# A change to a kernel

A Trainium2 kernel in raw Bass. Each change is traced through the code before it is run; then its result is given, and at the end why.

## The inputs

From the reference program:

~~~python
kernel_name = 'mk_adj_resnorm_d4_adj_256_d4dc5c'
~~~

The reference program's inputs, by name, type and shape:

~~~text
x: float32 [4096, 256]
adj: float32 [4096, 4096]
L0_gnn_Wqkv: float32 [256, 768]
L0_gnn_bqkv: float32 [768]
L0_gnn_Wout: float32 [256, 256]
L0_gnn_bout: float32 [256]
L0_gnn_graph_bias: float32 [1, 1, 1]
L1_gnn_W: float32 [256, 256]
L1_gnn_a: float32 [512]
L2_gnn_W: float32 [256, 256]
L2_gnn_b: float32 [256]
L3_gnn_W: float32 [256, 256]
~~~

## The kernel

This version passes the check below. Parts that the changes do not touch are left out, as marked.

~~~python
from contextlib import ExitStack
import concourse.bass as bass
from concourse import mybir
F32 = mybir.dt.float32
F32R = mybir.dt.float32r
BF16 = mybir.dt.bfloat16
ALU = mybir.AluOpType
ACT = mybir.ActivationFunctionType
AX = mybir.AxisListType
P = 128
N = 4096
D = 256
H = 4
HD = D // H
NT = N // P
DH = D // P
BANK = 512
# ... lines 18 to 31 left out
def first_and_rest(eng, count, body):
    body(0)
    with eng.Fori(1, count) as i:
        body(i)
class Space:
    def __init__(self, nc, ctx, phase):
        self.nc, self.ctx, self.phase = nc, ctx, phase
    def sb(self, name, shape, dtype=F32):
        return self.ctx.enter_context(self.nc.sbuf_tensor(f"{self.phase}_{name}", shape, dtype))
    def ps(self, name, shape=(P, BANK)):
        return self.ctx.enter_context(self.nc.psum_tensor(f"{self.phase}_{name}", list(shape), F32))
    def sem(self, name):
        return self.nc.alloc_semaphore(f"{self.phase}_{name}")
# ... lines 45 to 51 left out
class LayerNorm:
# ... lines 53 to 84 left out
    def normalise(self, dve, y, turn):
        dve.wait_ge(self.rstd_done, turn + 1)
        for t in range(self.tiles):
            dve.tensor_scalar(y[:, t, :], y[:, t, :], self.mean_var[:, t, 0:1], self.rstd[:, t:t + 1],
                              ALU.subtract, ALU.mult).then_inc(self.norm_done, 1)
# ... lines 90 to 95 left out
def layer0_attention(nc, shared, x, adj, Wqkv, bqkv, Wout, bout, graph_bias, v_heads, value_stored, x1, x1_stored, adjT):
    CT = 2
    CN = CT * P
    CHUNKS = N // CN
    PIECE = 1024
    PIECES = N // PIECE
    BEATS = CT * PIECES
    GROUP = NT // BEATS
# ... lines 104 to 107 left out
    HALF_TILES = NT // 2
    PT_SLOTS = 4
# ... lines 110 to 116 left out
    RUNS = N // RUN
# ... lines 118 to 126 left out
    BLOCK = BLOCK_TILES * P
    LATE_BLOCKS = 8
    SET_BLOCKS = N // P
    ROW_BLOCKS = SET_BLOCKS - LATE_BLOCKS
    WHOLE_SETS = 2
    BLOCKS = WHOLE_SETS * LATE_BLOCKS + NT // BLOCK_TILES * ROW_BLOCKS
    BLOCK_PLACES = 4
# ... lines 134 to 142 left out
    CHUNK_BLOCKS = sum(BLOCKS_AT.values())
# ... lines 144 to 146 left out
    with ExitStack() as ctx:
        sp = Space(nc, ctx, "at")
        kT = sp.sb("kT", [P, H, N], F32R)
        masked = sp.sb("masked", [P, MASKS, HALF], BF16)
        probs = sp.sb("probs", [P, BLOCK_PLACES * BLOCK + PLACES * CT * PIECE])
        bias = sp.sb("bias", [P, CT, N])
# ... lines 153 to 158 left out
        values = sp.sb("values", [P, TWINS, NT // TWINS, HD])
        pT = sp.sb("pT", [P, PT_SLOTS, GROUP * CN])
# ... lines 161 to 172 left out
        first = probs[:, 0:BLOCK_PLACES * BLOCK + 3 * CT * PIECE]
# ... lines 174 to 176 left out
        def in_first(at, *dims):
# ... lines 178 to 181 left out
            return first[:, at:at + size].rearrange(f"p ({' '.join(names)}) -> p {' '.join(names)}",
# ... lines 183 to 188 left out
        bk = first[:, 7680:7682]
        v_out = pT[:, 0:2, :].rearrange("p k (t d) -> p k t d", t=RUN_TILES)
# ... lines 191 to 221 left out
        pT_ready = sp.sem("pT_ready")
# ... lines 223 to 241 left out
        def half_at(c, i, e):
            t, pp = piece_at(i)
            g = 2 * i + e if c == 0 else 2 * BEATS + 2 * (len(NARROW) * (c - 1) + NARROW.index(i)) + e
# ... lines 245 to 247 left out
        def x_loads(c, first):
            return 16 * (2 * c + 1) if c == 0 or not first else 16 * 2 * c
# ... lines 250 to 253 left out
        def blocks_in(c, side, r):
            before = sum(n for slot, n in BLOCKS_AT.items() if slot < (side, r))
            first = CHUNK_BLOCKS * c + before
            return [b for b in range(first, first + BLOCKS_AT.get((side, r), 0)) if b < BLOCKS]
# ... lines 258 to 273 left out
        def halves(e):
            return slice(e * HD, (e + 1) * HD), slice((1 - e) * HD, (2 - e) * HD)
# ... lines 276 to 279 left out
        def sync_program(sync, early):
# ... lines 281 to 297 left out
            def store_block(b):
# ... lines 299 to 301 left out
                for g in range(SQUARES):
                    at = g * BLOCK_TILES * SQUARE
                    sync.dma_start(to[:, rows * (N // SET) + n * P // SET, k:k + BLOCK_KEYS, at:at + BLOCK_TILES * SQUARE],
# ... lines 305 to 349 left out
            def body(c, last):
                for h, half, side, j0 in sides():
                    for r in range(SIDE):
# ... lines 353 to 355 left out
                        elif side:
                            store_turned(c, side - 1, SIDE - 1)
                        elif c:
                            store_turned(c - 1, SIDES - 1, SIDE - 1)
                        if last:
                            early(sync, at)
# ... lines 362 to 400 left out
        def tensor_program(pe, early):
# ... lines 402 to 439 left out
            def make_scores(c, h, i, place=score_bank, unread=0, turned_out=0):
# ... lines 441 to 446 left out
                if turned_out:
                    pe.wait_ge(pT_ready, turned_out)
                else:
                    wait(pe, score_read, BEATS * u + i - unread)
                for bank in range(PIECE // BANK):
                    at = slice(bank * BANK, (bank + 1) * BANK)
                    col = pp * PIECE + bank * BANK
                    for part in range(2):
                        last = pe.matmul(place[:, at], q[:, q_place(h), part, t * P:(t + 1) * P],
                                         kT[:, h, col:col + BANK], start=part == 0, stop=part == 1)
                last.then_inc(score_made, 1)
            def turn_probs(s, j, place, place_read, place_copied):
                wait(pe, score_read, min(place_read, BEATS * UNITS))
                wait(pe, pT_ready, place_copied)
# ... lines 461 to 468 left out
            def aggregate(c, h, q):
# ... lines 470 to 473 left out
                pe.wait_ge(pT_ready, BEATS * s + 2 * (q + 1))
                for a in range(2 * GROUP):
                    side, slot = a % 2, (2 * q + a // GROUP) % PT_SLOTS
                    last = pe.matmul(o_bank[side * HD:(side + 1) * HD, 0:CN], values[:, q, a, :],
                                     pT[:, slot, a % GROUP * CN:(a % GROUP + 1) * CN], start=q == 0 and a < 2,
# ... lines 479 to 541 left out
            early(pe)
            pe.wait_ge(acc_ready, UNITS - 1)
            project(UNITS - 1, H - 1)
        def scalar_program(act):
            def keep_run(u):
                act.wait_ge(run_turned, u + 1)
                wait(act, value_made, 2 * (u - 1))
                act.activation(run_xT[:, u % 2, :], turn_bank[0][:], ACT.Copy).then_inc(run_kept, 1)
            def keep_keys(u, pair):
                act.wait_ge(key_made, 2 * u + pair + 1)
                for e in range(2):
                    rows = slice(e * HD, (e + 1) * HD)
# ... lines 554 to 556 left out
            def keep_xT(c):
                act.wait_ge(x_turned, c + 1)
                wait(act, q_made, H // 2 * c)
                act.activation(xT[:].rearrange("p a n -> p (a n)"), mixed_bank[:], ACT.Copy).then_inc(xT_ready, 1)
# ... lines 561 to 578 left out
            def keep_pT(s, j, place, first):
                act.wait_ge(turned, BEATS * s + j + 1)
                wait(act, aggregated, TWINS * s + j // 2 - 1)
                if first and j < 2:
                    for k in range(2):
                        act.wait_ge(value_stored[k], 16 * H * RUNS // 2)
                act.activation(pT[:, j % PT_SLOTS, :], place[:], ACT.Copy).then_inc(pT_ready, 1)
            def keep_oT(s):
                act.wait_ge(aggregated, TWINS * (s + 1))
                wait(act, projected, s)
                act.activation(oT[:], o_bank[:, 0:CN], ACT.Copy).then_inc(oT_ready, 1)
# ... lines 590 to 635 left out
        def vector_program(dve, early):
            def split_keys(u, pair):
                dve.wait_ge(key_hi, H * u + 2 * (pair + 1))
                for e in range(2):
                    rows, others = slice(e * HD, (e + 1) * HD), slice((1 - e) * HD, (2 - e) * HD)
                    at = slice(u * RUN, (u + 1) * RUN)
                    dve.scalar_tensor_tensor(out=kT[others, 2 * pair + e, at],
                                             in0=turn_bank[1][rows, pair * BANK:(pair + 1) * BANK],
                                             scalar=bk[rows, pair:pair + 1], in1=kT[rows, 2 * pair + e, at].bitcast(F32),
                                             op0=ALU.add, op1=ALU.subtract).then_inc(key_lo, 1)
# ... lines 646 to 681 left out
            def finish_q(c, h, e):
# ... lines 683 to 686 left out
                dve.scalar_tensor_tensor(out=q[rows, place, 1, :], in0=mixed_bank[rows, 0:CN], scalar=bias_row,
                                         in1=q[rows, place, 0, :].bitcast(F32), op0=ALU.add, op1=ALU.subtract)
                dve.tensor_scalar(q[others, place, 0, :], mixed_bank[rows, 0:CN], bias_row, None, ALU.add)\
                   .then_inc(q_lo, 1)
            def read_scores(c, h, i, place=score_bank):
# ... lines 692 to 699 left out
                elif h == 0:
                    dve.wait_ge(mask_used, half_at(c, i, 1)[0] + 1)
                at = slice(pp * PIECE, (pp + 1) * PIECE)
# ... lines 703 to 761 left out
            def body(c, last):
                for h, half, side, j0 in sides():
# ... lines 764 to 767 left out
                    for r in range(SIDE):
# ... lines 769 to 794 left out
                        if last:
                            early(dve, SIDE * side + r)
# ... lines 797 to 803 left out
def graph_layers(nc, shared, x1, adj, W1, a1, W2, b2, W3, x2, x3, out, adjT, x2_stored, x3_stored, out_stored):
    CT = 4
    CN = CT * P
    CHUNKS = N // CN
    PAIRS = NT // 2
    QUARTERS = 4
    QC = N // QUARTERS
    QP = PAIRS // QUARTERS
    ITEMS = QUARTERS * CT
    ALL = ITEMS * CHUNKS
    LEAD = ITEMS + CT
# ... lines 815 to 817 left out
    SQUARE = 32
    SQUARES = P // SQUARE
    PT_RING = 2
    KEPT = 4
    SETS = NT // KEPT
    RUNS = 2 * CHUNKS
    Y_LOAD = 5
    XS_RING = 4
    BLOCK_KEYS = P // SQUARE
    LATE_BLOCKS = 8
# ... lines 828 to 833 stand in the diff
    stored = [x2_stored, x3_stored, out_stored]
    def in_order(layer, c, k, t_first):
        if layer == 0:
            return t_first[:, c * CT + k, :]
        rows = (x2, x3)[layer - 1].rearrange("(s k q j) d -> s k j q d", k=KEPT, q=SQUARES, j=SQUARE)
        return rows[c, k]
    def parts_of(layer):
        return KEPT if layer < 2 else 1
    with ExitStack() as ctx:
# ... lines 843 to 858 stand in the diff
                size *= dim
            names = "abcd"[:len(dims)]
            sizes = {name: dim for name, dim in zip(names, dims)}
            return tensor[:, at:at + size].rearrange(f"p ({' '.join(names)}) -> p {' '.join(names)}", **sizes)
        weight = view(weights, 0, 2, QUARTERS, CT, QC)
# ... lines 864 to 869 stand in the diff
        turned_squares = early[:, 4096:4096 + 2 * CN].rearrange("p (b k t i) -> p b k t i", b=2, k=BLOCK_KEYS, t=CT)
        v_xT = view(weights, HALF_BIG + 3 * CT * QC, XT_RING, DH * CN)
        w_rows = view(dst_row, 3 * D, DH, D)
        a_rows = view(dst_row, (3 + DH) * D, 2, D)
        junk = dst_row[:, 7 * D:8 * D]
        wa_wide = view(dst_row, N - DH * P, DH, P)
        wa_dst = dst_row[:, N - DH * P - DH:N - DH * P]
        wa_src = dst_row[:, N - DH * P - 2 * DH:N - DH * P - DH]
        first_rows = view(dst_row, N - DH * P - 2 * DH - DVE_ROWS, DVE_ROWS // CT, CT)
# ... lines 879 to 885 stand in the diff
        row_sum = sp.sb("row_sum", [P, NT])
        no_row = sp.sb("no_row", [P, NT])
        row_safe = sp.sb("row_safe", [P, NT])
        half_power = sp.sb("half_power", [P, NT])
        inv_deg = [sp.sb(f"inv_deg{i}", [P, NT]) for i in (2, 3)]
        row_scale = [sp.sb(f"row_scale{i}", [P, NT]) for i in (2, 3)]
        max_part = sp.sb("max_part", [P, CT, QUARTERS + 1])
        max_dst = sp.sb("max_dst", [P, CT])
        max_sum = sp.sb("max_sum", [P, CT])
        max_leaky = sp.sb("max_leaky", [P, CT])
        shift = sp.sb("shift", [P, CT])
        sum_part = sp.sb("sum_part", [P, CT, QUARTERS])
# ... lines 898 to 901 left out
        pair_bank = [quad[:, 2 * i:2 * i + 2, :].rearrange("p a b -> p (a b)") for i in range(2)]
        four = sp.ps("four", (P, CT, BANK))
        upper = [four[:, i, :] for i in range(CT)]
        out_bank1 = [[upper[0], upper[1]], [upper[2], upper[3]]]
# ... lines 906 to 909 left out
        weights_loaded, w_in_loaded, late_loaded = sp.sem("weights_loaded"), sp.sem("w_in_loaded"), sp.sem("late_loaded")
# ... lines 911 to 915 left out
        wh_made, wh_kept, wh_read = sp.sem("wh_made"), sp.sem("wh_kept"), sp.sem("wh_read")
        dst_made, dst_ready = sp.sem("dst_made"), sp.sem("dst_ready")
        adj_loaded = [sp.sem(f"adj_loaded{i}") for i in range(2 * QUARTERS)]
        row_added, row_added_dve, row_steps = sp.sem("row_added"), sp.sem("row_added_dve"), sp.sem("row_steps")
        degree_steps = sp.sem("degree_steps")
        masked_dve, masked_pool = sp.sem("masked_dve"), sp.sem("masked_pool")
        edges_dve, edges_pool = sp.sem("edges_dve"), sp.sem("edges_pool")
        max_read, max_steps, shift_ready = sp.sem("max_read"), sp.sem("max_steps"), sp.sem("shift_ready")
        logit_ready, weight_ready = sp.sem("logit_ready"), sp.sem("weight_ready")
        sum_ready, inv_ready = sp.sem("sum_ready"), sp.sem("inv_ready")
        turned1, pT_ready, multiplied1 = sp.sem("turned1"), sp.sem("pT_ready"), sp.sem("multiplied1")
        out_back = sp.sem("out_back")
        tiles_loaded = [sp.sem(f"tiles_loaded{n}") for n in range(SETS)]
# ... lines 929 to 934 stand in the diff
        rows_hi_ready, rows_lo_ready = sp.sem("rows_hi_ready"), sp.sem("rows_lo_ready")
# ... lines 936 to 941 stand in the diff
            return e // ITEMS, e % ITEMS // CT, e % CT
        def by_pool(e):
            return e % 2 == 1 and e > DVE_ROWS and e != ITEMS - 1
        def corner_of(e):
            c, n, t = item(e)
            return c * CN % QC + t * P if n == c * CN // QC else None
        def masks_of(pool, e):
            return sum(by_pool(k) == pool for k in range(e + 1))
        def corners_of(pool, e):
# ... lines 951 to 989 left out
        def rows_at(r, pair):
            table = {0: LATE_TILES_2, CHUNKS - 1: TILES_IN_2, CHUNKS: LATE_TILES_3}.get(r, {})
            return [NT * (r > 0) + m for m in table.get(pair, ())]
        def load_x(sync, first, last, loaded):
            sync.wait_ge(shared.x1_stored, 16 * (last // 2))
            sync.dma_start(x_tile(first, last - first), old_tiles[0][:, first:last, :]).then_inc(v_loaded[loaded], 16)
        def load_first_adj(sync, n):
            sync.dma_start(weight[:, 0, n, :, :], adj_tiles[:, 0:CT, n * QC:(n + 1) * QC]).then_inc(adj_loaded[n], 16)
        def load_second_adj(sync, n):
            sync.dma_start(weight[:, 1, n, :, :], adj_tiles[:, CT:2 * CT, n * QC:(n + 1) * QC])\
                .then_inc(adj_loaded[QUARTERS + n], 16)
        def early_sync(sync, at):
# ... lines 1002 to 1013 left out
            if at == 25:
                sync.wait_ge(shared.turned, shared.turned_but_one)
                load_x(sync, 16, 30, 1)
                load_first_adj(sync, 3)
                for stored, blocks in zip(shared.block_stored, shared.blocks_stored):
                    sync.wait_ge(stored, blocks)
                load_second_adj(sync, 0)
            if at == 28:
                sync.wait_ge(shared.aggregated, shared.quarters - 2)
# ... lines 1023 to 1031 stand in the diff
                b = LATE_BLOCKS * (c + 1 - WHOLE_SETS) + k
                n = N // P - LATE_BLOCKS + k
                sync.wait_ge(late_turned, b + 1)
                to = adjT.rearrange("j (s k r) -> j s k r", k=CN // SQUARE, r=CN)
                at = n * BLOCK_KEYS % (CN // SQUARE)
                for g in range(SQUARES):
                    rows = slice(g * CT * SQUARE, (g + 1) * CT * SQUARE)
                    sync.dma_start(to[:, (c + 1) * (N // CN) + n * P // CN, at:at + BLOCK_KEYS, rows],
                                   turned_squares[g * SQUARE:(g + 1) * SQUARE, b % 2, :, :, :].rearrange("j k t i -> j k (t i)"))\
                        .then_inc(late_stored[b % 2], 16)
# ... lines 1042 to 1047 stand in the diff
                for q in range(SQUARES):
                    sync.dma_start(tiles[q * SQUARE:(q + 1) * SQUARE, n, :], kept[q, :, SETS * (r % CHUNKS) + n, :])\
                        .then_inc(tiles_loaded[n], 16)
            def load_y(layer, c):
                if layer == 0 and c == 0:
                    sync.wait_ge(turned1, 1)
                elif c == 0:
                    sync.wait_ge(stored[layer - 1], 16 * KEPT * CHUNKS)
                else:
                    sync.wait_ge(stored[layer], 16 * parts_of(layer) * c)
                for k in range(KEPT):
                    to = y[:, k, :] if layer == 0 else y[k * SQUARE:(k + 1) * SQUARE, :, :]
                    sync.dma_start(to, in_order(layer, c, k, old_tiles[layer])).then_inc(y_loaded, 16)
            def load_row_tile(layer, m):
                k = NT * (layer - 1) + m
                wait(sync, rows_lo_ready, k - XS_RING + 1)
                sync.wait_ge(stored[layer - 1], 16 * KEPT * (m // CT + 1))
                sync.dma_start(xs[:, k % XS_RING, :], old_tiles[layer][:, m, :]).then_inc(xs_loaded[k % XS_RING], 16)
            sync.wait_ge(shared.aggregated, shared.quarters)
            sync.dma_start(w_in, w2_rows).then_inc(w_in_loaded, 16)
            sync.wait_ge(shared.turned, shared.beats)
            load_adj(1, 2)
# ... lines 1070 to 1076 stand in the diff
                    if n == QUARTERS - 1:
                        load_y(0, c)
                    if c + 2 < CHUNKS:
                        load_adj(c + 2, n)
                    if n == 0 and c + 1 >= WHOLE_SETS:
                        for k in range(LATE_BLOCKS):
                            store_late(c, k)
            for stored_late in late_stored:
                sync.wait_ge(stored_late, 16 * SQUARES * LATE_BLOCKS * (CHUNKS - WHOLE_SETS) // 2)
            for m in range(13):
                load_row_tile(1, m)
            load_set(0, 0)
            load_set(0, 1)
            for m in range(13, 24):
                load_row_tile(1, m)
            load_set(0, 2)
            load_set(0, 3)
            for m in range(24, 28):
                load_row_tile(1, m)
# ... lines 1096 to 1101 stand in the diff
                    if c == 0 and n == Y_LOAD - 1:
                        for m in range(28, 32):
                            load_row_tile(layer, m)
                    if r == CHUNKS - 1:
                        for m in range(4 * n, 4 * n + 4) if n < 6 else range(24, 28) if n == SETS - 1 else ():
                            load_row_tile(2, m)
                    if n == (SETS - 1 if r == CHUNKS - 1 else Y_LOAD):
                        load_y(layer, c)
                    if r + 1 < RUNS:
                        load_set(r + 1, n)
            for t in range(CT):
                sync.wait_ge(ln.norm_done, CT * (3 * CHUNKS - 1) + t + 1)
                sync.dma_start(new_tiles[2][:, NT - CT + t, :], y[:, t, :]).then_inc(last_stored, 16)
            sync.wait_ge(last_stored, 16 * CT)
            sync.wait_ge(out_stored, 16 * (CHUNKS - 1))
        def gpsimd_program(pool):
# ... lines 1118 to 1132 left out
            def degrees():
                pool.wait_ge(row_steps, 3)
                pool.wait_ge(degree_steps, 1)
                pool.tensor_tensor(inv_deg[0][:], row_safe[:], half_power[:], ALU.pow).then_inc(degree_steps, 1)
                pool.tensor_tensor(inv_deg[1][:], row_sum[:], half_power[:], ALU.pow).then_inc(degree_steps, 1)
                pool.wait_ge(degree_steps, 3)
                pool.tensor_tensor(inv_deg[0][:], inv_deg[0][:], no_row[:], ALU.subtract).then_inc(degree_steps, 1)
                pool.wait_ge(degree_steps, 4)
                for scale, inv in zip(row_scale, inv_deg):
                    for q in range(SQUARES):
                        for k in range(KEPT):
                            pool.tensor_copy(scale[q * SQUARE:(q + 1) * SQUARE, :].rearrange("p (s k) -> p s k", k=KEPT)[:, :, k],
                                             inv[k * SQUARE:(k + 1) * SQUARE, :].rearrange("p (s q) -> p s q", q=SQUARES)[:, :, q])\
                                .then_inc(degree_steps, 1)
            for e in range(DVE_ROWS, LEAD):
                masks(e)
            for c in range(CHUNKS):
                for pair in range(PAIRS):
                    if c and pair == 6:
                        ln.power(pool, c - 1)
# ... lines 1153 to 1160 stand in the diff
                    store(C)
        def turn_x(pe, u):
            pe.wait_ge(v_loaded[u // 4], 16)
            if u == CHUNKS - 1:
                pe.wait_ge(v_loaded[2], 16)
            wait(pe, v_ready, u)
            for half in range(DH):
                for t in range(CT):
                    last = pe.transpose(upper[half][:, t * P:(t + 1) * P],
# ... lines 1170 to 1173 left out
        def tensor_program(pe):
# ... lines 1175 to 1218 left out
            def turn_pair(c, pair):
                g = PAIRS * c + pair
                if pair % QP == 0:
                    pe.wait_ge(weight_ready, ITEMS * c + CT * (pair // QP + 1))
                if g < 2:
                    pe.wait_ge(wh_read, CHUNKS)
                wait(pe, pT_ready, g - 1)
                for part in range(2):
                    col = (pair % QP * 2 + part) * P
                    for t in range(CT):
                        last = pe.transpose(pair_bank[g % 2][:, part * CN + t * P:part * CN + (t + 1) * P],
                                            weight[:, c % 2, pair // QP, t, col:col + P], ident[:])
                last.then_inc(turned1, 1)
            def multiply_pair(c, pair):
                g = PAIRS * c + pair
                pe.wait_ge(pT_ready, g + 1)
                if pair == 0:
                    if c == 0:
                        pe.wait_ge(v_ready, CHUNKS)
                    if c == 1:
# ... lines 1239 to 1244 stand in the diff
                        last = pe.matmul(out_bank1[c % 2][half], wh[:, m * D + half * P:m * D + (half + 1) * P],
                                         pT[:, g % PT_RING, part * CN:(part + 1) * CN], start=m == 0, stop=m == NT - 1)
                last.then_inc(multiplied1, 1)
            def back(c):
                for half in range(DH):
                    pe.wait_ge(outT_ready[half], c + 1)
                for t in range(CT):
                    for half in range(DH):
                        at = t % 2 * D + half * P
                        last = pe.transpose(out_bank1[c % 2][t // 2][:, at:at + P], outT[:, half, t * P:(t + 1) * P],
                                            ident[:])
                last.then_inc(out_back, 1)
            def project(r):
                C = CHUNKS + r
                for half in range(DH):
                    pe.wait_ge(outT_ready[half], C + 1)
                if r == CHUNKS:
                    pe.wait_ge(late_loaded, 16 * LATE_LOADS)
                pe.wait_ge(y_ready, C)
                w = w2 if r < CHUNKS else w3
# ... lines 1265 to 1273 left out
            def multiply_split(r, pair):
                g = PAIRS * r + pair
# ... lines 1276 to 1278 left out
                if c == 0:
                    pe.wait_ge(rows_lo_ready, NT * (layer - 1) + 2 * pair + 2)
                if pair == 0:
                    if r < 2:
                        pe.wait_ge(pT_ready, PAIRS * CHUNKS - 1 + r)
# ... lines 1284 to 1286 left out
                for part in range(2):
# ... lines 1288 to 1290 left out
                    first, final = m == 0, m == NT - 1
                    for half in range(DH):
                        at = slice(m * D + half * P, m * D + (half + 1) * P)
                        pe.matmul(out_bank3[r % 2][half], rows_hi[:, at], block_hi, start=first, stop=False)
# ... lines 1295 to 1297 left out
            for c in range(CHUNKS):
                for pair in range(PAIRS):
# ... lines 1300 to 1302 left out
                    elif c:
                        multiply_pair(c - 1, PAIRS - 1)
                    if pair == 2 and c:
                        back(c - 1)
            multiply_pair(CHUNKS - 1, PAIRS - 1)
            for r in range(RUNS):
                for pair in range(PAIRS):
# ... lines 1310 to 1316 left out
        def keep_out(eng, copy, half, C):
            if C < CHUNKS:
                eng.wait_ge(multiplied1, PAIRS * (C + 1))
                wait(eng, out_back, C)
                bank = out_bank1[C % 2][half]
            else:
                r = C - CHUNKS
                eng.wait_ge(multiplied3, PAIRS * (r + 1))
                eng.wait_ge(projected if r else out_back, r if r else CHUNKS)
                bank = out_bank3[r % 2][half]
            if C < CHUNKS:
                copy(outT[:, half, :], bank).then_inc(outT_ready[half], 1)
            else:
                copy(outT[:, half, :].rearrange("p (t g i) -> p g t i", t=CT, g=SQUARES),
                     bank.rearrange("p (g t i) -> p g t i", t=CT, g=SQUARES)).then_inc(outT_ready[half], 1)
        def scalar_program(act):
            def copy(out_, in_):
                return act.activation(out_, in_, ACT.Copy)
            def add_rows(e):
# ... lines 1336 to 1338 left out
                if t == 0:
                    act.wait_ge(adj_loaded[c % 2 * QUARTERS + n], 16 * (c // 2 + 1))
                if c >= WHOLE_SETS and n == QUARTERS - 1 and t == 0:
                    act.wait_ge(late_turned, LATE_BLOCKS * (c + 1 - WHOLE_SETS))
                part = weight[:, c % 2, n, t, :]
                act.activation(part, part, ACT.Copy, accum_out=row_part[:, c * CT + t, n:n + 1]).then_inc(row_added, 1)
            def exponential(e):
                c, n, t = item(e)
                if n == 0 and t == 0:
                    act.wait_ge(shift_ready, c + 1)
                    wait(act, inv_ready, c)
                act.wait_ge(logit_ready, e + 1)
                part = weight[:, c % 2, n, t, :]
                act.activation(part, part, ACT.Exp, bias=shift[:, t:t + 1], scale=1.0 - SLOPE,
                               accum_out=sum_part[:, t, n:n + 1]).then_inc(weight_ready, 1)
            def keep_pT(c, pair):
# ... lines 1355 to 1361 stand in the diff
                    act.wait_ge(degree_steps, 4 + 2 * SQUARES * KEPT)
# ... lines 1363 to 1368 stand in the diff
                               scale=row_scale[layer - 1][:, m:m + 1]).then_inc(rows_hi_ready, 1)
            def read_hi3(r, pair):
                g, n = PAIRS * r + pair, pair // 2
                slot = g % RING
                act.wait_ge(tiles_loaded[n], 16 * SQUARES * (r + 1))
                if g < 2:
                    act.wait_ge(logit_ready, ALL)
                elif g < RING:
                    act.wait_ge(multiplied1, PAIRS * (CHUNKS - 1) + QP * (g - 1))
                wait(act, multiplied3, g - RING + 1)
                part = pair % 2 * 2 * CN
                act.activation(split3[:, slot, 0, :], tiles[:, n, part:part + 2 * CN], ACT.Copy).then_inc(hi3_ready, 1)
            def keep_xT(u):
                act.wait_ge(v_turned, u + 1)
                wait(act, wh_made, CT * (u - XT_RING + 1))
                act.activation(v_xT[:, u % XT_RING, :], four[:, 0:DH, :].rearrange("p a b -> p (a b)"), ACT.Copy)\
                   .then_inc(v_ready, 1)
            def keep_wh(u, part):
                m = CT * u + 2 * part
                act.wait_ge(wh_made, m + 2)
                act.activation(x_tile(m, 2), quad[:, 2 * part:2 * part + 2, 0:D], ACT.Copy).then_inc(wh_kept, 1)
            for u in range(3):
                keep_xT(u)
            for u in range(CHUNKS):
                if u + 3 < CHUNKS:
                    keep_xT(u + 3)
                for part in range(2):
                    if u >= CHUNKS - 2:
                        exponential(2 * (u - CHUNKS + 2) + part)
                    keep_wh(u, part)
                for e in EARLY_ROWS.get(u, ()):
                    add_rows(e)
# ... lines 1401 to 1414 stand in the diff
                    if c == CHUNKS - 1 and pair in EARLY_SPLITS:
                        read_hi3(0, EARLY_SPLITS.index(pair))
            for r in range(RUNS):
                for pair in range(PAIRS):
                    if r or pair >= len(EARLY_SPLITS):
                        read_hi3(r, pair)
                    if pair == 1:
                        keep_out(act, copy, 0, CHUNKS + r - 1)
                    for k in rows_at(r, pair):
# ... lines 1424 to 1449 left out
        def vector_program(dve):
# ... lines 1451 to 1453 left out
            def read_max(e):
# ... lines 1455 to 1463 left out
                dve.tensor_tensor_reduce(out=part, in0=dst_row[:, n * QC:(n + 1) * QC], in1=part, scale=0.25,
                                         scalar=2 * NO_EDGE, op0=ALU.add, op1=ALU.max,
                                         accum_out=max_part[:, t, n:n + 1]).then_inc(max_read, 1)
                if c and e % ITEMS == ITEMS - 1:
                    make_shift(c)
            def read_half_max(e, half):
# ... lines 1470 to 1475 left out
                at = n * QC + half * CN
                dve.tensor_tensor_reduce(out=part, in0=dst_row[:, at:at + CN], in1=part, scale=0.25,
                                         scalar=2 * NO_EDGE, op0=ALU.add, op1=ALU.max,
                                         accum_out=max_part[:, t, n + half:n + half + 1]).then_inc(max_read, 1)
            def maxima_of(e):
                return e + 1 + (CT if e >= ITEMS - CT else 0)
            def make_shift(c):
                dve.wait_ge(max_read, maxima_of(ITEMS * (c + 1) - 1))
                at = slice(c * CT, (c + 1) * CT)
                dve.tensor_reduce(max_dst[:], max_part[:, :, 0:QUARTERS + (c == 0)], AX.X, ALU.max).then_inc(max_steps, 1)
# ... lines 1486 to 1488 left out
                dve.scalar_tensor_tensor(out=max_sum[:], in0=max_dst[:], scalar=4.0, in1=minus_src[:, at],
                                         op0=ALU.mult, op1=ALU.subtract).then_inc(max_steps, 1)
# ... lines 1491 to 1494 left out
                wait(dve, weight_ready, ITEMS * c)
                dve.scalar_tensor_tensor(out=shift[:], in0=minus_src[:, at], scalar=-1.0, in1=max_leaky[:],
                                         op0=ALU.mult, op1=ALU.subtract).then_inc(shift_ready, 1)
            def logits(e):
# ... lines 1499 to 1502 left out
                part = weight[:, c % 2, n, t, :]
                dve.scalar_tensor_tensor(out=part, in0=dst_row[:, n * QC:(n + 1) * QC],
                                         scalar=minus_src[:, c * CT + t:c * CT + t + 1],
                                         in1=part, op0=ALU.max, op1=ALU.add).then_inc(logit_ready, 1)
            def turn_late(c, k):
                b = LATE_BLOCKS * (c + 1 - WHOLE_SETS) + k
                n = QUARTERS - 1
                dve.wait_ge(adj_loaded[(c + 1) % 2 * QUARTERS + n], 16 * ((c + 1) // 2 + 1))
                wait(dve, late_stored[b % 2], 16 * SQUARES * (b // 2))
# ... lines 1512 to 1517 stand in the diff
                dve.tensor_reduce(sum_all[:], sum_part[:], AX.X, ALU.add).then_inc(sum_ready, 1)
                dve.wait_ge(sum_ready, c + 1)
                dve.reciprocal(inv_sum[:], sum_all[:]).then_inc(inv_ready, 1)
            def add_out(c):
                dve.wait_ge(out_back, c + 1)
                dve.wait_ge(y_loaded, 16 * KEPT * (c + 1))
                dve.wait_ge(inv_ready, c + 1)
                for t in range(CT):
                    last = dve.scalar_tensor_tensor(out=y[:, t, :], in0=out_bank1[c % 2][t // 2][:, t % 2 * D:(t % 2 + 1) * D],
# ... lines 1527 to 1531 left out
            def sum_rows():
                dve.wait_ge(row_added_dve, DVE_ROWS + 1)
                dve.wait_ge(row_added, ALL - DVE_ROWS)
                dve.tensor_reduce(row_sum[:], row_part[:], AX.X, ALU.add).then_inc(row_steps, 1)
                dve.wait_ge(row_steps, 1)
                dve.tensor_scalar(no_row[:], row_sum[:], 0.0, None, ALU.is_equal).then_inc(row_steps, 1)
                dve.wait_ge(row_steps, 2)
                dve.tensor_tensor(row_safe[:], row_sum[:], no_row[:], ALU.add).then_inc(row_steps, 1)
            def split_lo(k):
                layer, m = k // NT + 1, k % NT
                dve.wait_ge(rows_hi_ready, k + 1)
                dve.scalar_tensor_tensor(out=rows_lo[:, m * D:(m + 1) * D], in0=xs[:, k % XS_RING, :],
                                         scalar=row_scale[layer - 1][:, m:m + 1],
                                         in1=rows_hi[:, m * D:(m + 1) * D].bitcast(F32),
                                         op0=ALU.mult, op1=ALU.subtract).then_inc(rows_lo_ready, 1)
            def read_lo3(r, pair):
                g, n = PAIRS * r + pair, pair // 2
                slot, part = g % RING, pair % 2 * 2 * CN
                dve.wait_ge(hi3_ready, g + 1)
                dve.tensor_tensor(split3[:, slot, 1, :], tiles[:, n, part:part + 2 * CN],
                                  split3[:, slot, 0, :].bitcast(F32), ALU.subtract).then_inc(lo3_ready, 1)
            def add_relu(layer, c, ts):
                C = CHUNKS * layer + c
                if C == CHUNKS:
                    dve.wait_ge(late_loaded, 16 * LATE_LOADS)
# ... lines 1557 to 1566 left out
            def add_old(layer, c):
                C = CHUNKS * layer + c
# ... lines 1569 to 1576 left out
            def finish_last(C):
                dve.wait_ge(y_loaded, 16 * KEPT * (C + 1))
                dve.wait_ge(y_ready, C)
                for t in range(CT):
                    dve.wait_ge(last_projected, t + 1)
                    dve.tensor_scalar(relu[:, t, :], last_banks[t][:, 0:D],
                                      inv_deg[1][:, NT - CT + t:NT - CT + t + 1], 0.0, ALU.mult, ALU.max)\
# ... lines 1584 to 1600 left out
            def keep_dst(u):
                dve.wait_ge(dst_made, u + 1)
                dve.tensor_copy(dst_row[:, u * CN:(u + 1) * CN], upper[2 + u % 2]).then_inc(dst_ready, 1)
            def keep_src(u):
                dve.wait_ge(wh_kept, 2 * (u + 1))
# ... lines 1606 to 1637 left out
            for c in range(CHUNKS):
                for pair in range(PAIRS):
                    e = ITEMS * c + LEAD + pair
                    if pair == 1 and c:
                        keep_out(dve, dve.tensor_copy, 1, c - 1)
                    masks(e - 1)
                    read_max(e - 2)
                    logits(e - 3)
                    if WHOLE_SETS <= c + 1 < CHUNKS:
                        for k in LATE_AT.get(pair, ()):
                            turn_late(c, k)
                    if pair == 4 and c:
                        add_out(c - 1)
                    if pair == 7 and c:
# ... lines 1652 to 1664 stand in the diff
                for pair in range(PAIRS):
                    if r or pair >= len(EARLY_SPLITS):
                        read_lo3(r, pair)
                    if pair == 1:
                        keep_out(dve, dve.tensor_copy, 1, CHUNKS + r - 1)
                    if r == 0 and pair == 4:
                        add_out(CHUNKS - 1)
                    if r == CHUNKS and pair == 4:
                        add_rows(layer, c)
# ... lines 1674 to 1688 left out
def build(nc, x, adj, Wqkv, bqkv, Wout, bout, graph_bias, W1, a1, W2, b2, W3, out):
    v_heads = nc.dram_tensor("v_heads", [H, P, NT, HD], F32, kind="Internal").ap()
    x1 = nc.dram_tensor("x1", [N, D], F32, kind="Internal").ap()
    x2 = nc.dram_tensor("x2", [N, D], F32, kind="Internal").ap()
    x3 = nc.dram_tensor("x3", [N, D], F32, kind="Internal").ap()
    adjT = nc.dram_tensor("adjT", [32, N * N // 32], F32, kind="Internal").ap()
    value_stored = [nc.alloc_semaphore(f"value_stored{k}") for k in range(2)]
    x1_stored, x2_stored = nc.alloc_semaphore("x1_stored"), nc.alloc_semaphore("x2_stored")
    x3_stored, out_stored = nc.alloc_semaphore("x3_stored"), nc.alloc_semaphore("out_stored")
    with ExitStack() as ctx:
        shared = Shared(Space(nc, ctx, "all"), x1_stored)
        first = layer0_attention(nc, shared, x, adj, Wqkv, bqkv, Wout, bout, graph_bias, v_heads, value_stored, x1, x1_stored, adjT)
        others, early = graph_layers(nc, shared, x1, adj, W1, a1, W2, b2, W3, x2, x3, out, adjT, x2_stored, x3_stored,
# ... lines 1702 to 1704 left out
        def _(sync):
            first[0](sync, early[0])
            others[0](sync)
        @block.gpsimd
        def _(pool):
            first[1](pool)
            others[1](pool)
        @block.tensor
        def _(pe):
            first[2](pe, early[1])
            others[2](pe)
        @block.scalar
        def _(act):
            first[3](act)
            others[3](act)
        @block.vector
        def _(dve):
            first[4](dve, early[2])
# ... lines 1723 to 1725 left out
def kernel(**inputs):
# ... lines 1727 to 1735 left out
    out = nc.dram_tensor("out", [N, D], F32, kind="ExternalOutput").ap()
# ... lines 1737 to 1739 left out
~~~

## The check

Each version is built for the chip and then run in the instruction-level simulator with its race detector on. The run must end, and the outputs must be finite and agree with the reference within bounds. A version can fail by a data race, a semaphore race, a deadlock, NaN or inf, wrong values, a read of memory that it has not written, or a refusal by the build. The simulator fills memory that was never written with NaN and refuses most reads of bytes that still belong to an earlier tile.

## Change 1, to the kernel above

~~~diff
--- before.py
+++ after.py
@@ -828,6 +828,7 @@
     WHOLE_SETS = 2
     LATE_AT = {3: (0, 1), 5: (2, 3), 6: (4, 5), 7: (6, 7)}
     HALF_BIG = QUARTERS * CT * QC
+    SPLIT_PAIRS = (10, 12, 14)
     adj_tiles, w1_rows, w2_rows, w3_rows = tiles_of(adj), tiles_of(W1), tiles_of(W2), tiles_of(W3)
     old_tiles = [tiles_of(x1), tiles_of(x2), tiles_of(x3)]
     new_tiles = [tiles_of(x2), tiles_of(x3), tiles_of(out)]
@@ -843,16 +844,26 @@
         sp = Space(nc, ctx, "gl")
         first_use = ExitStack()
         with first_use:
-            first = Space(nc, first_use, "gl_first")
-            weights = first.sb("weights", [P, 2 * HALF_BIG])
-            dst_row = first.sb("dst_row", [P, N])
-            wh = first.sb("wh", [P, NT * D])
+            with ExitStack() as plain:
+                first = Space(nc, plain, "gl_first")
+                weights = first.sb("weights", [P, 2 * HALF_BIG])
+                dst_row = first.sb("dst_row", [P, N])
+                wh = first.sb("wh", [P, NT * D])
+            rounded = Space(nc, first_use, "gl_rounded")
+            weights_r = rounded.sb("weights", [P, 2 * HALF_BIG], F32R)
+            rounded.sb("dst_row", [P, N])
+            wh_r = rounded.sb("wh", [P, NT * D], F32R)
         rows_hi = sp.sb("rows_hi", [P, NT * D], F32R)
         rows_lo = sp.sb("rows_lo", [P, NT * D], F32R)
         units = sp.sb("units", [P, HALF_BIG])
         split3 = sp.sb("split3", [P, RING, 2, 2 * CN], F32R)
         row_part = sp.sb("row_part", [P, NT, QUARTERS])
-        early = sp.sb("early", [P, 5892])
+        with ExitStack() as plain:
+            early = Space(nc, plain, "gl").sb("early", [P, 5122])
+        early_r = sp.sb("early_r", [P, 5122], F32R)
+        with ExitStack() as plain:
+            late = Space(nc, plain, "gl").sb("late", [P, 6 * D])
+        late_r = sp.sb("late_r", [P, 6 * D], F32R)
         def view(tensor, at, *dims):
             size = 1
             for dim in dims:
@@ -864,6 +875,8 @@
         pT = view(early, 0, PT_RING, 2 * CN)
         relu = view(early, 0, CT, D)
         tiles = view(units, 0, SETS, KEPT * CN)
+        pT_hi = view(early_r, 0, PT_RING, 2 * CN)
+        weight_r = view(weights_r, 0, 2, QUARTERS, CT, QC)
         outT = view(early, 2048, DH, CN)
         y = view(early, 3072, CT, D)
         xs = view(early, 4096, XS_RING, D)
@@ -879,7 +892,7 @@
         w_ext = view(early, 0, DH, D + 1)
         w_in = view(early, 4610, DH, D)
         w2 = sp.sb("w2", [P, DH, D])
-        w3 = sp.sb("w3", [P, DH, D])
+        w3 = view(late, 2 * DH * D, DH, D)
         b_rows = sp.sb("b_rows", [P, D])
         ident = shared.ident
         minus_src = sp.sb("minus_src", [P, NT])
@@ -929,6 +942,7 @@
         hi3_ready, lo3_ready = sp.sem("hi3_ready"), sp.sem("lo3_ready")
         multiplied3, projected = sp.sem("multiplied3"), sp.sem("projected")
         late_turned, late_stored = sp.sem("late_turned"), [sp.sem(f"late_stored{k}") for k in range(2)]
+        wh_hi_ready, wh_lo_ready, pT_lo_ready = sp.sem("wh_hi_ready"), sp.sem("wh_lo_ready"), sp.sem("pT_lo_ready")
         outT_ready = [sp.sem(f"outT_ready{i}") for i in range(DH)]
         xs_loaded = [sp.sem(f"xs_loaded{i}") for i in range(XS_RING)]
         last_projected, last_added, last_stored = sp.sem("last_projected"), sp.sem("last_added"), sp.sem("last_stored")
@@ -936,6 +950,12 @@
         y_loaded, relu_ready, y_ready = sp.sem("y_loaded"), sp.sem("relu_ready"), sp.sem("y_ready")
         WEIGHT_LOADS = 3
         LATE_LOADS = 2
+        def split_wh(i):
+            at = slice(2 * SPLIT_PAIRS[i] * D, 2 * (SPLIT_PAIRS[i] + 1) * D)
+            return late_r[:, 2 * i * D:2 * (i + 1) * D], wh_r[:, at], wh[:, at]
+        def pT_lo(c, pair, half, count):
+            col = pair % QP * 2 * P
+            return weight_r[:, c % 2, pair // QP, half * CT // 2:half * CT // 2 + count, col:col + 2 * P]
         def x_tile(m, count=1):
             return wh[:, m * D:(m + count) * D].rearrange("p (a b) -> p a b", a=count)
         def item(e):
@@ -1023,9 +1043,14 @@
                 sync.dma_start(w_ext[:, :, 0:D], w1_rows).then_inc(w_ext_loaded, 16)
                 load_second_adj(sync, 1)
         def sync_program(sync):
+            def wait_split(c, n):
+                for pair in SPLIT_PAIRS:
+                    if pair // QP == n:
+                        sync.wait_ge(multiplied1, PAIRS * c + pair + 1)
             def load_adj(c, n):
                 if c > 1:
                     sync.wait_ge(turned1, PAIRS * (c - 2) + QP * (n + 1))
+                    wait_split(c - 2, n)
                 sync.dma_start(weight[:, c % 2, n, :, :], adj_tiles[:, c * CT:(c + 1) * CT, n * QC:(n + 1) * QC])\
                     .then_inc(adj_loaded[c % 2 * QUARTERS + n], 16)
             def store_late(c, k):
@@ -1042,6 +1067,7 @@
             def load_set(r, n):
                 if r == 0:
                     sync.wait_ge(turned1, PAIRS * (CHUNKS - 1) + QP * (n // 2 + 1))
+                    wait_split(CHUNKS - 1, n // 2)
                 else:
                     sync.wait_ge(lo3_ready, PAIRS * (r - 1) + 2 * (n + 1))
                 kept = adjT.rearrange("j (g q x) -> q j g x", q=SQUARES, x=KEPT * CN)
@@ -1070,7 +1096,6 @@
             load_x(sync, 30, 32, 2)
             sync.wait_ge(wh_made, NT)
             load_adj(1, 3)
-            sync.dma_start(w3[:], w3_rows).then_inc(late_loaded, 16)
             sync.dma_start(b_rows[:], b2.rearrange("(o d) -> o d", o=1).to_broadcast([P, D])).then_inc(late_loaded, 16)
             for c in range(CHUNKS - 1):
                 for n in range(QUARTERS):
@@ -1096,6 +1121,8 @@
             load_y(0, CHUNKS - 1)
             for n in range(4, SETS):
                 load_set(0, n)
+            sync.wait_ge(multiplied1, PAIRS * CHUNKS)
+            sync.dma_start(w3[:], w3_rows).then_inc(late_loaded, 16)
             for r in range(RUNS):
                 layer, c = layer_and_chunk(r)
                 for n in range(SETS):
@@ -1153,8 +1180,8 @@
                     if c and pair == 8:
                         store(c - 1)
                     masks(ITEMS * c + LEAD + pair)
-                if c == CHUNKS - 2:
-                    degrees()
+                    if c == CHUNKS - 2 and pair == 12:
+                        degrees()
             for C in range(CHUNKS - 1, 3 * CHUNKS):
                 ln.power(pool, C)
                 if C < 3 * CHUNKS - 1:
@@ -1239,6 +1266,24 @@
                         pe.wait_ge(dst_ready, CHUNKS)
                         pe.wait_ge(w_ready, 1)
                     wait(pe, y_ready, c - 1)
+                if pair in SPLIT_PAIRS:
+                    i = SPLIT_PAIRS.index(pair)
+                    if c == 0:
+                        pe.wait_ge(wh_lo_ready, i + 1)
+                    pe.wait_ge(pT_lo_ready, len(SPLIT_PAIRS) * c + i + 1)
+                    wh_hi, wh_lo, _ = split_wh(i)
+                    for part in range(2):
+                        m = 2 * pair + part
+                        hi = pT_hi[:, g % PT_RING, part * CN:(part + 1) * CN]
+                        lo = pT_lo(c, pair, part, CT // 2)
+                        for half in range(DH):
+                            at = slice(part * D + half * P, part * D + (half + 1) * P)
+                            bank = out_bank1[c % 2][half]
+                            pe.matmul(bank, wh_hi[:, at], hi, start=m == 0, stop=False)
+                            pe.matmul(bank.rearrange("p (a b) -> p a b", a=CT // 2), wh_hi[:, at], lo, start=False, stop=False)
+                            last = pe.matmul(bank, wh_lo[:, at], hi, start=False, stop=m == NT - 1)
+                    last.then_inc(multiplied1, 1)
+                    return
                 for part in range(2):
                     m = 2 * pair + part
                     for half in range(DH):
@@ -1355,7 +1400,14 @@
                 g = PAIRS * c + pair
                 act.wait_ge(turned1, g + 1)
                 wait(act, multiplied1, g - PT_RING + 1)
-                act.activation(pT[:, g % PT_RING, :], pair_bank[g % 2], ACT.Copy).then_inc(pT_ready, 1)
+                if pair in SPLIT_PAIRS:
+                    act.activation(pT_hi[:, g % PT_RING, :], pair_bank[g % 2], ACT.Copy).then_inc(pT_ready, 1)
+                else:
+                    act.activation(pT[:, g % PT_RING, :], pair_bank[g % 2], ACT.Copy).then_inc(pT_ready, 1)
+            def split_wh_hi(i):
+                act.wait_ge(wh_kept, SPLIT_PAIRS[i] + 1)
+                wh_hi, _, of = split_wh(i)
+                act.activation(wh_hi, of, ACT.Copy).then_inc(wh_hi_ready, 1)
             def split_hi(k):
                 layer, m = k // NT + 1, k % NT
                 if k == 0:
@@ -1363,6 +1415,7 @@
                 act.wait_ge(xs_loaded[k % XS_RING], 16 * (k // XS_RING + 1))
                 if layer == 1:
                     act.wait_ge(turned1, PAIRS * (CHUNKS - 1))
+                    act.wait_ge(multiplied1, PAIRS * (CHUNKS - 2) + SPLIT_PAIRS[-1] + 1)
                 else:
                     act.wait_ge(multiplied3, PAIRS * (CHUNKS - 1) + m // 2 + 1)
                 act.activation(rows_hi[:, m * D:(m + 1) * D], xs[:, k % XS_RING, :], ACT.Copy,
@@ -1401,14 +1454,16 @@
             for c in range(CHUNKS):
                 for pair in range(PAIRS):
                     keep_pT(c, pair)
+                    if c == 0 and 2 <= pair < 2 + len(SPLIT_PAIRS):
+                        split_wh_hi(pair - 2)
                     if pair == 1 and c:
                         keep_out(act, copy, 0, c - 1)
                     add_rows(ITEMS * c + LEAD + pair)
                     if pair < PAIRS - QP:
                         exponential(ITEMS * c + CT + pair)
-                    elif pair >= PAIRS - 2 and c + 1 < CHUNKS:
-                        for t in range(2):
-                            exponential(ITEMS * (c + 1) + 2 * (pair - PAIRS + 2) + t)
+                    elif pair == PAIRS - 2 and c + 1 < CHUNKS:
+                        for t in range(CT):
+                            exponential(ITEMS * (c + 1) + t)
                     if c == CHUNKS - 1:
                         for m in TILES_IN_1.get(pair, ()):
                             split_hi(m)
@@ -1512,6 +1567,16 @@
                 block = weight[:, (c + 1) % 2, n, :, k * P:(k + 1) * P]
                 dve.transpose(turned_squares[:, b % 2, :, :, :], block.rearrange("p t (k i) -> p k t i", i=SQUARE))\
                    .then_inc(late_turned, 1)
+            def split_wh_lo(i):
+                dve.wait_ge(wh_hi_ready, i + 1)
+                wh_hi, wh_lo, of = split_wh(i)
+                dve.tensor_tensor(wh_lo, of, wh_hi.bitcast(F32), ALU.subtract).then_inc(wh_lo_ready, 1)
+            def keep_pT_lo(c, pair):
+                g = PAIRS * c + pair
+                dve.wait_ge(pT_ready, g + 1)
+                dve.tensor_tensor(pT_lo(c, pair, 0, CT), pair_bank[g % 2].rearrange("p (a b) -> p a b", a=CT),
+                                  pT_hi[:, g % PT_RING, :].bitcast(F32).rearrange("p (a b) -> p a b", a=CT), ALU.subtract)\
+                   .then_inc(pT_lo_ready, 1)
             def invert_sums(c):
                 dve.wait_ge(weight_ready, ITEMS * (c + 1))
                 wait(dve, y_ready, c)
@@ -1652,13 +1717,17 @@
                         ln.normalise(dve, y, c - 1)
                     if pair == 12:
                         invert_sums(c)
+                        if c == CHUNKS - 2:
+                            sum_rows()
+                    if c == 0 and 5 <= pair < 5 + len(SPLIT_PAIRS):
+                        split_wh_lo(pair - 5)
+                    if pair in SPLIT_PAIRS:
+                        keep_pT_lo(c, pair)
                     if c == CHUNKS - 1:
                         for m in TILES_IN_1.get(pair, ()):
                             split_lo(m)
                         if pair in EARLY_SPLITS:
                             read_lo3(0, EARLY_SPLITS.index(pair))
-                if c == CHUNKS - 2:
-                    sum_rows()
             for r in range(RUNS):
                 layer, c = layer_and_chunk(r - 1)
                 quick = r in (0, CHUNKS)
~~~

### Trace

1. The hunks in order.
- `SPLIT_PAIRS = (10, 12, 14)` is added.
- `weights`, `dst_row` and `wh` are allocated and released, then allocated again as `weights_r`, a dummy and `wh_r` in F32R. `early` shrinks from 5892 to 5122 words with a twin `early_r`. `late`/`late_r` of 1536 words is new.
- Views `pT_hi` and `weight_r` are added. `w3` becomes the last 512 words of `late`.
- Semaphores `wh_hi_ready`, `wh_lo_ready` and `pT_lo_ready` are added, with helpers `split_wh` and `pT_lo`.
- `wait_split` is added in `load_adj` and `load_set`. The `w3` load moves after `multiplied1 >= 128`.
- Pool `degrees()` moves to c=6, pair 12.
- PE `multiply_pair` gets a branch with three products. ACT `keep_pT` gets an F32R branch. `split_wh_hi` and a wait in `split_hi` are new.
- The four next-chunk exponentials all move to pair 14. DVE gets `split_wh_lo` and `keep_pT_lo`, and `sum_rows` moves to c=6, pair 12.

2. Layout. CT=4, CN=512, CHUNKS=8, PAIRS=16, QP=4, QC=1024, HALF_BIG=16384. The twins have equal sizes and are taken after the first group is released, in the same order, so they land on the same bytes. That is the overlay which `rows_hi` already uses. Do all views fit `early`? pT ends at 2048, outT at 3072, y at 4096, xs and `turned_squares` at 5120, and `w_in` at 4610+512=5122. Exactly full, so it closes.

3. Space. Before: 5892+512+512=6916 words for early, w2 and w3. After: 5122+1536+512=7170. Growth is 254 words, 1016 bytes per partition. The `read_hi3` waits (slots 0 and 1 on `dst_row`, 2 to 5 on `wh`) imply RING=6, so the overlaid group is 128+16+32=176 KiB=180224 bytes. Adding row_part 512, early 20488, late 6144, w2 2048 and b_rows 1024 gives 210440. Against about 208 KiB, about 2,400 bytes remain. `ident` is probably 512. minus_src 128, four row vectors 512, inv_deg and row_scale 512, max_part 80, four small ones 64 and sum_part 64 give 1872. The LayerNorm statistics, the shared space and lines 898-901 are left out, so the sum stays open with about 500 bytes for them. Nothing printed exceeds the limit.

4. Shapes of the low part. `pT_lo(c, pair, 0, CT)` is [128,4,256]; `pair_bank` split with a=4 is [128,4,256]. Part 0 holds words 0-511, blocks 0 and 1; `pT_lo(c,pair,part,2)` takes blocks 2*part and 2*part+1. The output bank viewed as [128,2,256] matches, 512 fp32 in one bank. Pair 10 uses n=2, col 512; pair 12 uses n=3, col 0; pair 14 uses n=3, col 512.

5. Does the low part overwrite live weights? `turn_pair` reads exactly these columns for t=0..3, and `last.then_inc(turned1, 1)` follows. ACT waits `turned1, g + 1`, then raises pT_ready; DVE waits `pT_ready, g + 1`. Pair 14 does not touch pair 15's columns 768-1023. This is ordered through completions.

6. Is `pair_bank[g % 2]` overwritten while DVE reads it? For this bank, `turn_pair` for g+2 waits only `pT_ready, g - 1` in its own numbering, which is ACT's copy of g. But PE issues turn(g+1), multiply(g), turn(g+2), and multiply(g) contains `pe.wait_ge(pT_lo_ready, len(SPLIT_PAIRS) * c + i + 1)`. For c=0, pair 10 the value is 1; for c=3, pair 12 it is 11; for c=7, pair 14 it is 24. That wait holds PE's queue before turn(g+2). ACT has finished its read before DVE begins, so there is no bank conflict. For g=126 the same wait stands before the first `multiply_split`, which reuses these banks.

7. `pT_hi` slot reuse. `wait(act, multiplied1, g - PT_RING + 1)` means that copy g+2 needs multiply g complete, which needed the low part of g. DVE's read is therefore over.

8. Refill of the weights. `load_adj(c, n)` adds `multiplied1` 16(c-2)+11 for n=2 and 16(c-2)+13, +15 for n=3. For c=2 these are 11, 13 and 15, the multiplies of pairs 10, 12 and 14. `load_set(0,4)` and `(0,5)` wait 123; sets 6 and 7 wait 127. `rows_hi` and `rows_lo` cover half 0, whose last user is c=6: the new wait is 16*6+14+1=111. Each covers its last low-part read.

9. The split of `wh`. ACT waits `wh_kept, SPLIT_PAIRS[i] + 1`; keep_wh increments once per pair in order, so 11, 13 and 15 are right. DVE overwrites the source in place at c=0, pairs 5 to 7, after wh_hi_ready. PE reads at pair 10 after `wh_lo_ready` 1. The fp32 branch never touches these pairs. Lines 1606-1637 are left out, so other readers there are not seen.

10. `w3` against the third `wh_hi`, words 1024-1535: the load waits `multiplied1` 128, after every use. Could that wait form a cycle? Row tiles up to 27, `load_y(0, CHUNKS - 1)` and all sets of r=0 are issued before it, and tiles 28-31 need chunk 7's store in any case. `project` reads w3 first at r=8 behind `late_loaded, 16 * LATE_LOADS` = 32; both loads still increment. No cycle.

11. `sum_rows` at c=6, pair 12. ACT's `add_rows(96+20+pair)` reaches e=127 at pair 11, so row_added completes. That trip needs multiply(6,9) and late_turned 48 at e=124, which DVE supplies by pair 7. No DVE work after pair 12 is needed. Pool's degrees then waits row_steps 3; its masks at pair 12 start at e=128, past the end.

12. Exponentials at pair 14. `shift_ready, c + 2` comes from DVE `read_max(16c+31)` at pair 13, whose make_shift needs weight_ready 16(c+1), reached at ACT pair 11. `inv_ready` comes at DVE pair 12. Logits 16c+16..19 are made by pair 2. DVE pair 14 waits on ACT only for keep_pT(14), issued before the exponentials. All four t are still done once, and the next trip starts with e=16(c+1)+4. It closes.

13. Ring of split waits at pairs 12 and 14: ACT's keep_pT(12) needs multiply(10), which needs DVE's pair 10, which needs ACT's pair 10. Every arrow points backward.

14. Operands. The new matmuls are F32R on both sides, and each operand is written by ACT or DVE through an F32R name. `keep_pT_lo` has one PSUM input, within the VectorE limit that the Trainium skill gives under PSUM. The m values are 20, 21, 24, 25, 28 and 29, so `start` is false, the has_written bits were set at m=0, and the fp32 pairs add into the same bank. hi*hi + hi*lo + lo*hi drops only lo*lo.

15. Weighing. No printed line gives a race, cycle or wrong block. The riskiest new access is DVE's second read of `pair_bank`, closed by the `pT_lo_ready` wait ahead of turn(g+2) on PE. What remains is the narrow space total and tensors after `late` shifting over attention memory, neither decided by printed lines. The forecast is a pass.

Verdict before the run: it passes the check (chance of passing: 80 in 100).

### Result

The version passed the check. It also gave the right result on a Trainium2 chip.

## Why change 1 passed

A near version failed with a data race:

~~~text
RaceCondition: Single-core race (core 0)
WRITE(gl_row_sum) without proper synchronization with prior op READ(gl_row_sum) which is Pool instruction #357, but this WRITE is only synchronized with Pool instructions through #353.
Prior Instruction I-3698 :  PL TensorTensor out=[dt.float32@gl_inv_deg3_set:[[32, 128], [1, 32]]] in=[dt.float32@gl_row_sum_set:[[32, 128], [1, 32]], dt.float32@gl_half_power_set:[[32, 128], [1, 32]]] op=AluOpType.pow  update:S[gl_degree_steps]++1
[cut]
~~~

From that version to this one:

~~~diff
--- before.py
+++ after.py
@@ -1718,10 +1718,10 @@
                     if pair == 12:
                         invert_sums(c)
+                        if c == CHUNKS - 2:
+                            sum_rows()
                     if c == 0 and 5 <= pair < 5 + len(SPLIT_PAIRS):
                         split_wh_lo(pair - 5)
                     if pair in SPLIT_PAIRS:
                         keep_pT_lo(c, pair)
-                        if c == CHUNKS - 2:
-                            sum_rows()
                     if c == CHUNKS - 1:
                         for m in TILES_IN_1.get(pair, ()):
~~~

`sum_rows` rewrites `row_sum` through a `tensor_reduce`, and Pool's `degrees` reads it with `pool.tensor_tensor(inv_deg[1][:], row_sum[:], half_power[:], ALU.pow)`. No printed DVE line waits for that read before the reduce, so the code is safe only if the reduce runs once. Here it sits under `if pair == 12:` and `if c == CHUNKS - 2:`, one trip in the whole kernel, with `degrees` held by `pool.wait_ge(row_steps, 3)`.

The near version had the same call inside `if pair in SPLIT_PAIRS:`. With `SPLIT_PAIRS = (10, 12, 14)` its guard holds three times in chunk 6. The first call raised `row_steps` to 3 and released Pool. A later call wrote `row_sum` again, and its own waits on counts 1 and 2 were already met. The message names this pair: a WRITE of `gl_row_sum` against the Pool pow that reads it into `gl_inv_deg3`.

The deciding rule comes from the code and the message: a write after another engine's read must be ordered after that read, or must not happen.

The other exposed access, DVE's second read of `pair_bank`, is held by PE's wait on `pT_lo_ready` in `multiply_pair`. No run removed that wait.

The trace in hindsight. The forecast was right. Step 11 placed `sum_rows` at chunk 6, pair 12, and found `row_added` complete at pair 11 and Pool released by `row_steps` 3. It did not say that the safety of `row_sum` rests on a single call. Step 6 closed the new PSUM read.

Recounted, 210440 bytes, 1016 bytes of growth, and the waits 123, 127 and 111 hold.



Step 3 inferred RING and guessed the size of `ident`. Step 6 took the turn-before-multiply order partly from lines left out, and step 9 left other readers of `wh` unseen. The result settles that the space fits, and the chip run gave the right result.

To carry over. When a call is moved into a loop, count how many trips satisfy its guard. A helper that rewrites a buffer another engine reads, with waits on fixed semaphore counts, is safe only for its first call, unless something else orders a later call after that read.
